# A change to a kernel

A Trainium2 kernel in raw Bass. Each change is traced through the code before it is run; then its result is given, and at the end why.

## The inputs

From the reference program:

~~~python
kernel_name = 'mk_seq_postln_d1_jaxref_r4_8657d5'
~~~

The reference program's inputs, by name, type and shape:

~~~text
L0_attn_x: float32 [1, 4096, 512]
L0_attn_w_qkv: float32 [512, 1536]
L0_attn_w_out: float32 [512, 512]
L0_attn_decay_param: float32 [16]
L0_ffn_gate_w: float32 [64, 512]
L0_ffn_gate_up_proj: float32 [64, 512, 384]
L0_ffn_down_proj: float32 [64, 192, 512]
L0_ffn_shared_gate_w: float32 [384, 512]
L0_ffn_shared_up_w: float32 [384, 512]
L0_ffn_shared_down_w: float32 [512, 384]
~~~

## The kernel

This version passes the check below. Parts that the changes do not touch are left out, as marked.

~~~python
from contextlib import ExitStack
import numpy as np
import concourse.bass as bass
from concourse import mybir
F32 = mybir.dt.float32
F32R = mybir.dt.float32r
BF16 = mybir.dt.bfloat16
U32 = mybir.dt.uint32
ALU = mybir.AluOpType
ACT = mybir.ActivationFunctionType
AX = mybir.AxisListType
P = 128
HEADS = 16
TOP_K = 6
CAP = 128
EPS_NORM = 1e-5
EPS_DEN = 1e-6
class Queue:
    def __init__(self, name, sem):
        self.name, self.sem, self.count, self.items, self.seen = name, sem, 0, [], {}
    def wait(self, *ticks):
        for tick in ticks:
            if tick is None:
                continue
            sem, value = tick
            if self.seen.get(id(sem), 0) < value:
                self.seen[id(sem)] = value
                self.items.append((None, sem, value))
    def do(self, make, *ticks):
        self.wait(*ticks)
        self.count += 1
        self.items.append((make, self.sem, 1))
        return self.sem, self.count
    def quiet(self, make, *ticks):
        self.wait(*ticks)
        self.items.append((make, None, 0))
    def dma(self, make, lane, *ticks):
        self.wait(*ticks)
        lane.count += 16
        self.items.append((make, lane.sem, 16))
        return lane.sem, lane.count
    def flush(self, engine):
        for make, sem, value in self.items:
            if make is None:
                engine.wait_ge(sem, value)
            elif sem is None:
                make()
            else:
                make().then_inc(sem, value)
class Lane:
    def __init__(self, sem):
        self.sem, self.count = sem, 0
class Ring:
    def __init__(self, buffers):
        self.buffers, self.left, self.n = buffers, [() for _ in buffers], 0
    def take(self):
        slot = self.n % len(self.buffers)
        self.n += 1
        left, self.left[slot] = self.left[slot], None
        assert left is not None, "the slot's last use has not been left"
        return slot, self.buffers[slot], left
    def leave(self, slot, *ticks):
        self.left[slot] = ticks
class Map:
    def __init__(self, nc, start, end):
        self.nc, self.at, self.end = nc, start, end
    def place(self, name, shape, dt=F32):
        size = int(np.prod(shape[1:])) * (2 if dt == BF16 else 4)
        offset = self.at
        self.at += (size + 31) // 32 * 32
        assert self.at <= self.end, (name, self.at, self.end)
        return self.nc.alloc_sbuf_tensor_at(name, shape, dt, offset=offset)
def build(nc, x, x_t, w_qkv, w_out, decay_param, gate_t, w_gu, w_down, sg_t, su_t, sd_t, out):
    T, D = x.shape
    E, _, GU = w_gu.shape
    I = GU // 2
    SI = sg_t.shape[1]
    BT = 512
    NB = T // BT
    NJ = BT // P
    NT = T // P
    KC = D // P
    SC = SI // P
    IH = I // 2
    SLOTS = E * CAP
    HW = D // HEADS
    TAIL = 2
    NW = 5
    assert SC < NJ and KC == NJ and SI == GU
    x1_dram = nc.dram_tensor("x1_rows", (T, D), F32, kind="Internal").ap()
    x1t_dram = nc.dram_tensor("x1_turned", (D, T), F32, kind="Internal").ap()
    acc_dram = nc.dram_tensor("acc_rows", (T, D), F32, kind="Internal").ap()
    table_dram = nc.dram_tensor("slot_table", (SLOTS, 2), U32, kind="Internal").ap()
    start, end = (nc.sbuf_base + 31) // 32 * 32, nc.sbuf_usable_end
    both = Map(nc, start, end)
# ... lines 96 to 103 left out
    att = Map(nc, both.at, end)
# ... lines 105 to 107 left out
    x_hi = [att.place(f"x_hi{i}", [P, KC, BT], F32R) for i in range(2)]
    x_lo = [att.place(f"x_lo{i}", [P, KC, BT], F32R) for i in range(2)]
    projected_end = att.at
    wout_hi = att.place("wout_hi", [P, KC, D], F32R)
    wout_lo = att.place("wout_lo", [P, KC, D], F32R)
    gate_sb = att.place("gate_sb", [P, KC, E])
    before = att.place("before", [P, P], BF16)
# ... lines 115 to 118 left out
    expert_no = att.place("expert_no", [P, E], BF16)
    decay = att.place("decay", [P, KC])
    xres = [att.place(f"xres{i}", [P, D]) for i in range(2)]
    e_sb = [att.place(f"e{i}", [P, BT]) for i in range(2)]
    relu_sb = [att.place("relu", [P, BT])]
    phi_k = att.place("phi_k", [P, BT])
    kv = att.place("kv", [P, BT])
    run_k = att.place("run_k", [P, BT])
    run_kv = att.place("run_kv", [P, BT])
    phi_q = att.place("phi_q", [P, BT])
    qk = [att.place(f"qk{i}", [P, BT]) for i in range(KC + 1)]
    state = att.place("state", [P, KC, 2])
    num = [att.place(f"num{i}", [P, BT]) for i in range(KC + 2)]
    att_hi = att.place("att_hi", [P, KC, BT], F32R)
    att_lo = att.place("att_lo", [P, KC, BT], F32R)
    rden = att.place("rden", [P, NJ, HEADS])
    rden_hi = att.place("rden_hi", [HEADS, BT], F32R)
    rden_lo = att.place("rden_lo", [HEADS, BT], F32R)
    x1_sb = [att.place(f"x1_{i}", [P, D]) for i in range(NJ)]
    x1t_sb = [att.place(f"x1t{i}", [P, KC, P]) for i in range(2)]
    neg_max = att.place("neg_max", [P, 1])
    e_route = att.place("e_route", [P, E])
    e_sum = att.place("e_sum", [P, 1])
# ... lines 142 to 146 left out
    chosen = [att.place(f"chosen{i}", [P, TOP_K, E], BF16) for i in range(2)]
    placed = att.place("placed", [P, TOP_K, E])
    place = att.place("place", [P, TOP_K])
    slot_of = att.place("slot_of", [P, NT, TOP_K], U32)
    pairs = att.place("pairs", [P, NT, TOP_K, 2], U32)
    exp = Map(nc, both.at, projected_end)
    sg_hi = exp.place("sg_hi", [P, KC, SI], F32R)
    sg_lo = exp.place("sg_lo", [P, KC, SI], F32R)
    su_hi = exp.place("su_hi", [P, KC, SI], F32R)
    su_lo = exp.place("su_lo", [P, KC, SI], F32R)
    sd_hi = exp.place("sd_hi", [P, SC, D], F32R)
    sd_lo = exp.place("sd_lo", [P, SC, D], F32R)
    x1t_stage = exp.place("x1t_stage", [P, KC, BT])
    x1t_hi = exp.place("x1t_hi", [P, KC, BT], F32R)
    x1t_lo = exp.place("x1t_lo", [P, KC, BT], F32R)
    hid_hi = exp.place("hid_hi", [P, SC, BT], F32R)
    hid_lo = exp.place("hid_lo", [P, SC, BT], F32R)
    tanh_s = exp.place("tanh_s", [P, BT])
    silu_s = exp.place("silu_s", [P, BT])
    hid_s = exp.place("hid_s", [P, BT])
    late = Map(nc, projected_end, end)
    shared_rows = [late.place(f"shared_rows{b}", [P, NJ, D]) for b in range(NB - TAIL)]
    wgu_buf += [late.place(f"wgu{i}", [P, KC, GU]) for i in range(2, NW)]
    wdn_buf += [late.place(f"wdn{i}", [IH, 2, D]) for i in range(2, NW)]
    xg = [late.place(f"xg{i}", [P, D]) for i in range(3)]
    xgt = [late.place(f"xgt{i}", [P, KC, P]) for i in range(2)]
# ... lines 173 to 176 left out
    hid_et = [late.place(f"hid_et{i}", [IH, 2, P]) for i in range(2)]
    fin_map = Map(nc, both.at - 2 * 4 * (KC * GU + 2 * D), both.at)
    fin_sb = [fin_map.place(f"fin{i}", [P, NJ, D]) for i in range(2)]
    print('MAP', start, end, both.at, projected_end, att.at, exp.at, late.at)
    ctx = ExitStack()
    with ctx:
        def sem(name):
            return ctx.enter_context(nc.semaphore(name))
        banks = [ctx.enter_context(nc.psum_tensor(f"bank{i}", [P, 512], F32)) for i in range(8)]
        PE = Queue("PE", sem("pe"))
        DVE = Queue("DVE", sem("dve"))
        SCA = Queue("ACT", sem("act"))
        POOL = Queue("POOL", sem("pool"))
        SP = Queue("SP", None)
        V, S, G, M, Y = nc.vector, nc.scalar, nc.gpsimd, nc.tensor, nc.sync
        last = {}
        def lanes(name, n):
            return [Lane(sem(f"{name}{i}")) for i in range(n)]
        def load(name, dst, src, *ticks):
            return SP.dma(lambda: Y.dma_start(dst, src), Lane(sem(f"ld_{name}")), *ticks)
        def split(hi, lo, src, t_src, *left):
            t_hi = SCA.do(lambda: S.copy(hi, src), t_src, *left)
            t_lo = DVE.do(lambda: V.tensor_tensor(lo, src, hi.bitcast(F32), ALU.subtract), t_hi, t_src, *left)
            return t_hi, t_lo
        def group(out_ap, products, *ticks):
            n = len(products)
            for i, (a, b) in enumerate(products):
                make = lambda a=a, b=b, i=i: M.matmul(out_ap, a, b, start=(i == 0), stop=(i == n - 1))
                PE.wait(*(ticks if i == 0 else ()))
                t = PE.do(make) if i == n - 1 else PE.quiet(make)
            return t
        def three(a_hi, a_lo, b_hi, b_lo):
            return [(a_hi, b_hi), (a_hi, b_lo), (a_lo, b_hi)]
        t = POOL.do(lambda: G.memset(ident[:, :], 0.0))
# ... lines 211 to 220 left out
        per_chunk = P // HW
        def head_mask(buf, rows_are_channels):
            t = POOL.do(lambda: G.memset(buf, 1.0))
            for sign, base in ((1, 0), (-1, HW - 1)):
# ... lines 225 to 248 left out
        wqkv_ready, wout_ready = {}, {}
        def stage_weights(key, src, hi, lo, ready):
            slot, buf, left = num_ring.take()
            shape = buf[:, :]
# ... lines 253 to 258 left out
        x_staged, x_ready, x_left = {}, {}, {}
        def load_x(b, k):
            slot, buf, left = x_ring.take()
            src = x_t[k * P:(k + 1) * P, b * BT:(b + 1) * BT]
            x_staged[b, k] = slot, buf, SP.dma(lambda: Y.dma_start(buf[:, :], src), x_lane[slot], *left)
# ... lines 264 to 271 left out
        PARTS = (1, 2, 0)
# ... lines 273 to 292 left out
        ps_proj = Ring(banks[0:3])
        e_ring, relu_ring, qk_ring = Ring(e_sb), Ring(relu_sb), Ring(qk)
        num_ready, qk_ready, state_tick = {}, {}, {}
        def project_group(b, c, n):
# ... lines 297 to 304 left out
            return slot, ps, mm
        def feature_map(dst, n, b, c, *dst_left):
            slot, ps, mm = project_group(b, c, n)
            es, e, e_left = e_ring.take()
            rs, r, r_left = relu_ring.take()
            te = SCA.do(lambda: S.activation(e[:, :], ps[:, :], ACT.Exp), mm, *e_left)
            tr = SCA.do(lambda: S.activation(r[:, :], ps[:, :], ACT.Relu), *r_left)
            ps_proj.leave(slot, tr)
            t = DVE.do(lambda: V.scalar_tensor_tensor(out=dst[:, :], in0=e[:, :], scalar=1.0, in1=r[:, :],
                                                      op0=ALU.min, op1=ALU.add), te, tr, *dst_left)
            e_ring.leave(es, t)
            relu_ring.leave(rs, t)
            return t, mm
        running = {}
        def project_k(b, c):
            running["k"], _ = feature_map(phi_k, 0, b, c, *last.get("phi_k", ()))
        def scan_k(b, c):
            dec = decay[:, c:c + 1].to_broadcast([P, BT])
            running["rk"] = DVE.do(lambda: V.tensor_tensor_scan(
                out=run_k[:, :], data0=dec, data1=phi_k[:, :], initial=state[:, c, 0:1],
                op0=ALU.mult, op1=ALU.add), running["k"], t_decay, t_state, state_tick.get(c), *last.get("run_k", ()))
        def project_v(b, c):
            running["v"] = project_group(b, c, 1)
        def scan_kv(b, c):
# ... lines 329 to 337 left out
            last["kv"] = (running["rkv"],)
        def project_q(b, c):
            t_q, mm_q = feature_map(phi_q, 2, b, c, *last.get("phi_q", ()))
            if c == KC - 1:
                x_left[b] = mm_q
            t_sk = SCA.do(lambda: S.copy(state[:, c, 0:1], run_k[:, BT - 1:BT]), running["rk"])
            t_skv = SCA.do(lambda: S.copy(state[:, c, 1:2], run_kv[:, BT - 1:BT]), running["rkv"])
            state_tick[c] = t_skv
            qs, qkb, q_left = qk_ring.take()
            t_qk = DVE.do(lambda: V.tensor_tensor(qkb[:, :], phi_q[:, :], run_k[:, :], ALU.mult), t_q, *q_left)
            ns, nm, n_left = num_ring.take()
            t_num = POOL.do(lambda: G.tensor_tensor(nm[:, :], phi_q[:, :], run_kv[:, :], ALU.mult),
                            t_q, running["rkv"], *n_left)
            last["run_k"] = (t_qk, t_sk)
            last["run_kv"] = (t_num, t_skv)
            last["phi_q"] = (t_qk, t_num)
            qk_ready[b, c] = (qs, qkb, t_qk)
            num_ready[b, c] = (ns, nm, t_num)
# ... lines 356 to 372 left out
        def turn_rden(b):
            slot, ps, left = ps_send.take()
            PE.wait(den_tick[b], t_ident, *left)
            for j in range(NJ):
                make = lambda j=j: M.transpose(ps[0:HEADS, j * P:(j + 1) * P], rden[:, j, :], ident[:, :])
# ... lines 378 to 390 left out
        def split_att():
            b, c, ns, nm, t = att_open.pop(0)
            att_ready[b, c] = split(att_hi[:, c, :], att_lo[:, c, :], nm[:, :], t, att_left.get(b - 1))
            num_ring.leave(ns, *att_ready[b, c])
        xres_ring, xres_lane, xres_ready = Ring(xres), lanes("xres_lane", len(xres)), {}
        def load_xres(b, j):
            slot, buf, left = xres_ring.take()
            row = b * BT + j * P
            t = SP.dma(lambda: Y.dma_start(buf[:, :], x[row:row + P, :]), xres_lane[slot], *left)
            xres_ready[b, j] = (slot, buf, t)
        norms = [0]
        def norm(buf, t_src):
            i = norms[0] % 2
            norms[0] += 1
            t = DVE.do(lambda: V.bn_stats(stats[:, :], buf), t_src, *last.get("stats", ()))
            t_mv = DVE.do(lambda: V.bn_aggr(mv[i][:, :], stats[:, :]), t, *last.get(f"mv{i}", ()))
            last["stats"] = (t_mv,)
            t = POOL.do(lambda: G.tensor_scalar(rstd[i][:, :], mv[i][:, 1:2], EPS_NORM, None, ALU.add),
                        t_mv, *last.get(f"mv{i}", ()))
            t_r = POOL.do(lambda: G.tensor_tensor(rstd[i][:, :], rstd[i][:, :], minus_half[:, :], ALU.pow), t, t_half)
            def apply():
                t = DVE.do(lambda: V.tensor_scalar(buf, buf, mv[i][:, 0:1], rstd[i][:, 0:1],
                                                   ALU.subtract, ALU.mult), t_r, t_mv)
                last[f"mv{i}"] = (t,)
                return t
            return apply
# ... lines 417 to 445 left out
        x1t_ring, x1t_lane, x1t_stored = Ring(x1t_sb), lanes("x1t_lane", len(x1t_sb)), {}
# ... lines 447 to 498 left out
        def count_before(b, j):
            i = b * NJ + j
            cs, ch, t_c, t_w = routing[b, j]
            PE.wait(t_c, t_before, *last.get("ps_count", ()))
            for k in range(TOP_K):
                make = lambda k=k: M.matmul(ps_count[:, 0:E], before[:, :], ch[:, k, :],
# ... lines 505 to 515 left out
            t_pl = DVE.do(lambda: V.tensor_reduce(place[:, :], placed[:, :, :], AX.X, ALU.add), t_p, *last.get("place", ()))
# ... lines 517 to 521 left out
        def count_rest(b, j):
            cs, ch, t_p, t_slot, t_w = routing[b, j]
            PE.wait(t_p)
            for k in range(TOP_K):
                make = lambda k=k: M.matmul(ps_count[:, 0:E], not_before[:, :], ch[:, k, :],
# ... lines 527 to 537 left out
        w_ready, w_left = {}, {}
        def load_expert(e, *ticks):
            s = e % NW
            SP.dma(lambda: Y.dma_start(wgu_buf[s][:, :, :], w_gu[e].rearrange("(k p) n -> p k n", p=P)), w_lane[s],
                   w_left.get(e - NW), *ticks)
            w_ready[e] = SP.dma(lambda: Y.dma_start(wdn_buf[s][:, :, :],
                                                    w_down[e].rearrange("(h p) n -> p h n", p=IH)), w_lane[s])
        OUT = {(2, 1): (1, 0), (3, 0): (1, 1), (3, 2): (1, 2), (0, 1): (2, 3)}
        DIVIDE = {(1, 0): 0, (1, 1): 1, (1, 2): 2, (2, 0): 3}
        def mix_piece(it, c, at):
            if (c, at) in DIVIDE and 0 <= it - 1 < NB:
                divide(it - 1, DIVIDE[c, at])
            if (c, at) in OUT:
                back, j = OUT[c, at]
                if 0 <= it - back < NB:
                    out_project(it - back, j)
            if c == 0 and 0 <= it - 1 < NB:
                if at < 2:
                    sum_heads(it - 1, range(at * NJ // 2, (at + 1) * NJ // 2))
        def attention_step(it, c):
            working = it < NB
            n = it * KC + c - 2 * KC
            tile = (n // KC, n % KC) if 0 <= n < NT else None
            n -= 1
            before_tile = (n // KC, n % KC) if 0 <= n < NT else None
            if before_tile:
                choose(*before_tile)
            if it + 1 < NB:
                split_x(it + 1, c)
                ahead = (it + 1) * KC + c + 2
                if ahead < NB * KC:
                    load_x(ahead // KC, ahead % KC)
            if working:
                project_k(it, c)
            while att_open:
                split_att()
            mix_piece(it, c, 0)
            if before_tile:
                count_before(*before_tile)
            if working:
                project_v(it, c)
                scan_k(it, c)
            if before_tile:
                place_choices(*before_tile)
            while att_open:
                split_att()
            if tile:
                turn(*tile)
            if working:
                scan_kv(it, c)
            while x1_open:
                store_x1()
            mix_piece(it, c, 1)
            if working:
                project_q(it, c)
            while att_open:
                split_att()
            if c == 0 and 0 <= it - 1 < NB:
                turn_rden(it - 1)
            if before_tile:
                count_rest(*before_tile)
            if tile:
                score_experts(*tile)
            mix_piece(it, c, 2)
            if before_tile:
                scatter_choices(*before_tile)
            if 0 <= it - 1 < NB:
                for j in {1: (0, 1), 2: (2,), 3: (3,)}.get(c, ()):
                    load_xres(it - 1, j)
        for it in range(NB):
            for c in range(KC):
                attention_step(it, c)
        load_expert(0)
        load_expert(1)
        projected = (x_left[NB - 1], (DVE.sem, DVE.count), (SCA.sem, SCA.count))
        shared_lane = lanes("shared_lane", 1)[0]
        shared_w = {}
        def split_shared(name, src, hi, lo, n):
            view = x1t_stage[:, :, :].rearrange("p k t -> p (k t)")[:, 0:n * src.shape[2]].rearrange("p (k t) -> p k t", k=n)
            t = SP.dma(lambda: Y.dma_start(view, src), shared_lane, *projected, *last.get("x1t_stage", ()))
            SCA.wait(*projected)
            DVE.wait(*projected)
            last["x1t_stage"] = shared_w[name] = split(hi[:, :, :], lo[:, :, :], view, t)
        ps_up, ps_down = Ring(banks[0:2]), Ring(banks[2:3])
        x1t_split, hid_ready, rows_ready = {}, {}, {}
        def shared_load(b):
            src = x1t_dram.rearrange("(k p) t -> p k t", p=P)[:, :, b * BT:(b + 1) * BT]
            t = SP.dma(lambda: Y.dma_start(x1t_stage[:, :, :], src), shared_lane,
                       *[x1t_stored[b, j] for j in range(NJ)], *last["x1t_stage"])
            x1t_split[b] = t
        def shared_split(b):
            ticks = []
            for k in range(KC):
                ticks += split(x1t_hi[:, k, :], x1t_lo[:, k, :], x1t_stage[:, k, :], x1t_split[b], *last.get("x1t_hi", ()))
            last["x1t_stage"] = x1t_split[b] = tuple(ticks)
        def shared_up(b, c):
            cols = slice(c * P, (c + 1) * P)
            gs, psg, g_left = ps_up.take()
            products = []
            for k in range(KC):
                products += three(sg_hi[:, k, cols], sg_lo[:, k, cols], x1t_hi[:, k, :], x1t_lo[:, k, :])
            mm_g = group(psg[:, :], products, *shared_w["g"], *x1t_split[b], *g_left)
            t = SCA.do(lambda: S.activation(tanh_s[:, :], psg[:, :], ACT.Tanh, scale=0.5), mm_g, *last.get("tanh_s", ()))
            t_silu = DVE.do(lambda: V.scalar_tensor_tensor(out=silu_s[:, :], in0=tanh_s[:, :], scalar=1.0, in1=psg[:, :],
                                                           op0=ALU.add, op1=ALU.mult), t, *last.get("silu_s", ()))
            last["tanh_s"] = (t_silu,)
            ps_up.leave(gs, t_silu)
            yield
            us, psu, u_left = ps_up.take()
            products = []
            for k in range(KC):
                products += three(su_hi[:, k, cols], su_lo[:, k, cols], x1t_hi[:, k, :], x1t_lo[:, k, :])
            mm_u = group(psu[:, :], products, *shared_w["u"], *u_left)
            if c == SC - 1:
                last["x1t_hi"] = (mm_u,)
            t = DVE.do(lambda: V.scalar_tensor_tensor(out=hid_s[:, :], in0=silu_s[:, :], scalar=0.5, in1=psu[:, :],
                                                      op0=ALU.mult, op1=ALU.mult), t_silu, mm_u, *last.get("hid_s", ()))
            last["silu_s"] = (t,)
            ps_up.leave(us, t)
            hid_ready[b, c] = split(hid_hi[:, c, :], hid_lo[:, c, :], hid_s[:, :], t, *last.get("hid_hi", ()))
            last["hid_s"] = hid_ready[b, c]
            yield
        def shared_down(b, j):
            tok = slice(j * P, (j + 1) * P)
            slot, ps, left = ps_down.take()
            products = []
            for c in range(SC):
                products += three(hid_hi[:, c, tok], hid_lo[:, c, tok], sd_hi[:, c, :], sd_lo[:, c, :])
            mm = group(ps[:, :], products, *shared_w["d"], *[t for c in range(SC) for t in hid_ready[b, c]], *left)
            if j == NJ - 1:
                last["hid_hi"] = (mm,)
            if b < NB - TAIL:
                t = SCA.do(lambda: S.copy(shared_rows[b][:, j, :], ps[:, :]), mm)
                ps_down.leave(slot, t)
                rows_ready[b, j] = (shared_rows[b][:, j, :], t, None)
            else:
                rows_ready[b, j] = (ps[:, :], mm, slot)
        def shared_units():
            shared_load(0)
            for b in range(NB):
                shared_split(b)
                if b + 1 < NB:
                    shared_load(b + 1)
                for c in range(SC):
                    yield from shared_up(b, c)
                for j in range(NJ):
                    shared_down(b, j)
                    if b >= NB - TAIL:
                        finish_tile(b, j)
                    if j % 2:
                        yield
        UNITS = 2 * SC + NJ // 2
        fin_lane, fin_out = lanes("fin_lane", 2), lanes("fin_out", 2)
        fin_in, written, normed = {}, {}, {}
        def finish_load(b):
            src = acc_dram[b * BT:(b + 1) * BT, :].rearrange("(j p) d -> p j d", p=P)
            fin_in[b] = SP.dma(lambda: Y.dma_start(fin_sb[b % 2][:, :, :], src), fin_lane[b % 2],
                               added[0], w_left[E - 1], w_left[E - 2], written.get(b - 2))
        def finish_tile(b, j):
            if b not in fin_in:
                finish_load(b)
            z = fin_sb[b % 2][:, j, :]
            rows, t_rows, slot = rows_ready[b, j]
            t = DVE.do(lambda: V.tensor_tensor(z, rows, z, ALU.add), fin_in[b], t_rows)
            if slot is not None:
                ps_down.leave(slot, t)
            normed[b, j] = norm(z, t)()
            if j == NJ - 1:
                dst = out[b * BT:(b + 1) * BT, :].rearrange("(j p) d -> p j d", p=P)
                written[b] = SP.dma(lambda: Y.dma_start(dst, fin_sb[b % 2][:, :, :]), fin_out[b % 2],
                                    *[normed[b, i] for i in range(NJ)])
        split_shared("g", sg_t.rearrange("(k p) n -> p k n", p=P), sg_hi, sg_lo, KC)
        units = shared_units()
        for c in range(KC):
            attention_step(NB, c)
            if c == 0:
                split_shared("u", su_t.rearrange("(k p) n -> p k n", p=P), su_hi, su_lo, KC)
            if c == 1:
                split_shared("d", sd_t.rearrange("(k p) n -> p k n", p=P), sd_hi, sd_lo, SC)
        done_units = 0
        for c in range(KC):
            attention_step(NB + 1, c)
        attention_step(NB + 2, 0)
        attention_end = tuple((q.sem, q.count) for q in (PE, DVE, SCA, POOL))
        table_in = load("table_in", table_sb[:, :, :], table_v, scattered[-1], table_empty)
        ps_xg, ps_gu, ps_ht, ps_eo = Ring(banks[3:4]), Ring(banks[4:6]), Ring(banks[6:7]), Ring(banks[7:8])
        xg_ring, xgt_ring, eo_ring = Ring(xg), Ring(xgt), Ring(eo)
        hid_e_ring, hid_et_ring = Ring(hid_e), Ring(hid_et)
        xg_lane, add_lane = lanes("xg_lane", len(xg)), Lane(sem("add_lane"))
        xg_ready, xgt_ready, hid_e_ready, added = {}, {}, {}, [None]
        def gather(e):
            slot, buf, left = xg_ring.take()
            t = POOL.dma(lambda: G.indirect_dma_start(
                buf[:, :], None, x1_dram, bass.IndirectOffsetOnAxis(table_sb[:, e, 0:1], 0),
                bounds_check=T - 1, oob_is_err=False), xg_lane[slot], table_in, *left)
            xg_ready[e] = (slot, buf, t)
        def turn_rows(e):
            gs, buf, t_g = xg_ready[e]
            ps_slot, ps, left = ps_xg.take()
            PE.wait(t_g, *left)
            for k in range(KC):
                make = lambda k=k: M.transpose(ps[:, k * P:(k + 1) * P], buf[:, k * P:(k + 1) * P], ident[:, :])
# ... lines 740 to 761 left out
        def turn_hidden(e):
            hs, h, t_h = hid_e_ready[e]
            slot, ps, left = ps_ht.take()
            PE.wait(t_h, *left)
            for k in range(2):
                make = lambda k=k: M.transpose(ps[0:IH, k * P:(k + 1) * P], h[:, k * IH:(k + 1) * IH], ident[:, :])
# ... lines 768 to 773 left out
        def down(e, ts, ht, t):
            slot, ps, left = ps_eo.take()
            w = wdn_buf[e % NW]
            mm = group(ps[:, :], [(ht[:, k, :], w[:, k, :]) for k in range(2)], t, *left)
            hid_et_ring.leave(ts, mm)
            w_left[e] = mm
            es, eob, e_left = eo_ring.take()
            t = SCA.do(lambda: S.activation(eob[:, :], ps[:, :], ACT.Copy, scale=table_sb[:, e, 1:2].bitcast(F32)),
                       mm, table_in, *e_left)
            ps_eo.leave(slot, t)
            return es, eob, t
        def add_rows(e, es, eob, t):
            a = POOL.dma(lambda: G.indirect_dma_start(
                acc_dram, bass.IndirectOffsetOnAxis(table_sb[:, e, 0:1], 0), eob[:, :], None,
                bounds_check=T - 1, oob_is_err=False, compute_op=ALU.add), add_lane, t, added[0])
            added[0] = a
            eo_ring.leave(es, a)
        for q in (SP, PE, DVE, SCA, POOL):
            q.wait(*attention_end)
        POOL.wait(*x1_stored)
        for e in range(2, NW):
            load_expert(e)
        for _ in range(UNITS):
            next(units)
            done_units += 1
        AHEAD = len(xg)
        for e in range(AHEAD - 1):
            gather(e)
        turn_rows(0)
        pending = turned = None
        total = (NB - TAIL) * UNITS
        for e in range(E):
            if e + AHEAD - 1 < E:
                gather(e + AHEAD - 1)
# ... lines 808 to 813 left out
                pending = (e - 1, *down(e - 1, *turned))
                if e - 1 + NW < E:
                    load_expert(e - 1 + NW)
            while done_units < total and (done_units - UNITS) * E < (e + 1) * (total - UNITS):
                next(units)
                done_units += 1
            turned = turn_hidden(e)
        add_rows(*pending)
        add_rows(E - 1, *down(E - 1, *turned))
        for b in range(NB - TAIL):
            finish_load(b) if b not in fin_in else None
            for j in range(NJ):
                finish_tile(b, j)
        for _ in units:
            pass
        SP.wait(*[written[b] for b in range(NB - 2, NB)])
        block = ctx.enter_context(nc.Block())
        @block.sync
        def _(eng):
            SP.flush(eng)
        @block.scalar
        def _(eng):
            SCA.flush(eng)
        @block.vector
        def _(eng):
            DVE.flush(eng)
        @block.gpsimd
        def _(eng):
            POOL.flush(eng)
        @block.tensor
        def _(eng):
            PE.flush(eng)
def kernel(**inputs):
# ... lines 847 to 850 left out
    B, T, D = x.shape
    rows = x.reshape(B * T, D)
# ... lines 853 to 861 left out
    aps = {name: nc.dram_tensor(name, v.shape, mybir.dt.from_np(v.dtype), kind="ExternalInput").ap()
           for name, v in arrays.items()}
    out = nc.dram_tensor("out", (B * T, D), F32, kind="ExternalOutput").ap()
# ... lines 865 to 868 left out
~~~

## The check

Each version is built for the chip and then run in the instruction-level simulator with its race detector on. The run must end, and the outputs must be finite and agree with the reference within bounds. A version can fail by a data race, a semaphore race, a deadlock, NaN or inf, wrong values, a read of memory that it has not written, or a refusal by the build. The simulator fills memory that was never written with NaN and refuses most reads of bytes that still belong to an earlier tile.

## Change 1, to the kernel above

~~~diff
--- before.py
+++ after.py
@@ -84,9 +84,9 @@
     IH = I // 2
     SLOTS = E * CAP
     HW = D // HEADS
-    TAIL = 2
+    TAIL = 4
     NW = 5
-    assert SC < NJ and KC == NJ and SI == GU
+    assert SC < NJ and KC == NJ and SI == GU and NB % 2 == 0
     x1_dram = nc.dram_tensor("x1_rows", (T, D), F32, kind="Internal").ap()
     x1t_dram = nc.dram_tensor("x1_turned", (D, T), F32, kind="Internal").ap()
     acc_dram = nc.dram_tensor("acc_rows", (T, D), F32, kind="Internal").ap()
@@ -108,6 +108,14 @@
     x_hi = [att.place(f"x_hi{i}", [P, KC, BT], F32R) for i in range(2)]
     x_lo = [att.place(f"x_lo{i}", [P, KC, BT], F32R) for i in range(2)]
     projected_end = att.at
+    e_sb = [att.place(f"e{i}", [P, BT]) for i in range(2)]
+    relu_sb = [att.place("relu", [P, BT])]
+    phi_k = att.place("phi_k", [P, BT])
+    kv = att.place("kv", [P, BT])
+    run_k = att.place("run_k", [P, BT])
+    run_kv = att.place("run_kv", [P, BT])
+    phi_q = att.place("phi_q", [P, BT])
+    qk = [att.place(f"qk{i}", [P, BT]) for i in range(KC + 1)]
     wout_hi = att.place("wout_hi", [P, KC, D], F32R)
     wout_lo = att.place("wout_lo", [P, KC, D], F32R)
     gate_sb = att.place("gate_sb", [P, KC, E])
@@ -119,14 +127,6 @@
     expert_no = att.place("expert_no", [P, E], BF16)
     decay = att.place("decay", [P, KC])
     xres = [att.place(f"xres{i}", [P, D]) for i in range(2)]
-    e_sb = [att.place(f"e{i}", [P, BT]) for i in range(2)]
-    relu_sb = [att.place("relu", [P, BT])]
-    phi_k = att.place("phi_k", [P, BT])
-    kv = att.place("kv", [P, BT])
-    run_k = att.place("run_k", [P, BT])
-    run_kv = att.place("run_kv", [P, BT])
-    phi_q = att.place("phi_q", [P, BT])
-    qk = [att.place(f"qk{i}", [P, BT]) for i in range(KC + 1)]
     state = att.place("state", [P, KC, 2])
     num = [att.place(f"num{i}", [P, BT]) for i in range(KC + 2)]
     att_hi = att.place("att_hi", [P, KC, BT], F32R)
@@ -134,8 +134,6 @@
     rden = att.place("rden", [P, NJ, HEADS])
     rden_hi = att.place("rden_hi", [HEADS, BT], F32R)
     rden_lo = att.place("rden_lo", [HEADS, BT], F32R)
-    x1_sb = [att.place(f"x1_{i}", [P, D]) for i in range(NJ)]
-    x1t_sb = [att.place(f"x1t{i}", [P, KC, P]) for i in range(2)]
     neg_max = att.place("neg_max", [P, 1])
     e_route = att.place("e_route", [P, E])
     e_sum = att.place("e_sum", [P, 1])
@@ -147,25 +145,33 @@
     chosen = [att.place(f"chosen{i}", [P, TOP_K, E], BF16) for i in range(2)]
     placed = att.place("placed", [P, TOP_K, E])
     place = att.place("place", [P, TOP_K])
+    kept_from = att.at
+    x1_sb = [att.place(f"x1_{i}", [P, D]) for i in range(NJ)]
+    x1t_sb = [att.place(f"x1t{i}", [P, KC, P]) for i in range(2)]
     slot_of = att.place("slot_of", [P, NT, TOP_K], U32)
     pairs = att.place("pairs", [P, NT, TOP_K, 2], U32)
-    exp = Map(nc, both.at, projected_end)
-    sg_hi = exp.place("sg_hi", [P, KC, SI], F32R)
-    sg_lo = exp.place("sg_lo", [P, KC, SI], F32R)
-    su_hi = exp.place("su_hi", [P, KC, SI], F32R)
-    su_lo = exp.place("su_lo", [P, KC, SI], F32R)
-    sd_hi = exp.place("sd_hi", [P, SC, D], F32R)
-    sd_lo = exp.place("sd_lo", [P, SC, D], F32R)
-    x1t_stage = exp.place("x1t_stage", [P, KC, BT])
-    x1t_hi = exp.place("x1t_hi", [P, KC, BT], F32R)
-    x1t_lo = exp.place("x1t_lo", [P, KC, BT], F32R)
-    hid_hi = exp.place("hid_hi", [P, SC, BT], F32R)
-    hid_lo = exp.place("hid_lo", [P, SC, BT], F32R)
-    tanh_s = exp.place("tanh_s", [P, BT])
-    silu_s = exp.place("silu_s", [P, BT])
-    hid_s = exp.place("hid_s", [P, BT])
-    late = Map(nc, projected_end, end)
+    chunk = 3 * KC * P * 4
+    half = KC * BT * 4
+    hi_at, lo_at = both.at, both.at + KC * chunk
+    x_at = lo_at + KC * chunk + 2 * BT * 4
+    sg_hi = Map(nc, hi_at, hi_at + chunk).place("sg_hi", [P, KC, SI], F32R)
+    sg_lo = Map(nc, lo_at, lo_at + chunk).place("sg_lo", [P, KC, SI], F32R)
+    su_hi = Map(nc, hi_at + chunk, hi_at + 2 * chunk).place("su_hi", [P, KC, SI], F32R)
+    su_lo = Map(nc, lo_at + chunk, lo_at + 2 * chunk).place("su_lo", [P, KC, SI], F32R)
+    sd_hi = Map(nc, hi_at + 2 * chunk, hi_at + 3 * chunk).place("sd_hi", [P, SC, D], F32R)
+    sd_lo = Map(nc, lo_at + 2 * chunk, lo_at + 3 * chunk).place("sd_lo", [P, SC, D], F32R)
+    x1t_stage = Map(nc, x_at, x_at + half).place("x1t_stage", [P, KC, BT])
+    x1t_hi = Map(nc, x_at + 2 * half, x_at + 3 * half).place("x1t_hi", [P, KC, BT], F32R)
+    x1t_lo = Map(nc, x_at + half, x_at + 2 * half).place("x1t_lo", [P, KC, BT], F32R)
+    hid_hi = Map(nc, x_at + 3 * half, x_at + 4 * half).place("hid_hi", [P, SC, BT], F32R)
+    hid_lo = Map(nc, hi_at + 3 * chunk, lo_at).place("hid_lo", [P, SC, BT], F32R)
+    rest = Map(nc, lo_at + 3 * chunk, lo_at + 4 * chunk)
+    tanh_s = rest.place("tanh_s", [P, BT])
+    silu_s = rest.place("silu_s", [P, BT])
+    hid_s = rest.place("hid_s", [P, BT])
+    late = Map(nc, projected_end, kept_from)
     shared_rows = [late.place(f"shared_rows{b}", [P, NJ, D]) for b in range(NB - TAIL)]
+    late_weights_at = late.at
     wgu_buf += [late.place(f"wgu{i}", [P, KC, GU]) for i in range(2, NW)]
     wdn_buf += [late.place(f"wdn{i}", [IH, 2, D]) for i in range(2, NW)]
     xg = [late.place(f"xg{i}", [P, D]) for i in range(3)]
@@ -177,7 +183,8 @@
     hid_et = [late.place(f"hid_et{i}", [IH, 2, P]) for i in range(2)]
     fin_map = Map(nc, both.at - 2 * 4 * (KC * GU + 2 * D), both.at)
     fin_sb = [fin_map.place(f"fin{i}", [P, NJ, D]) for i in range(2)]
-    print('MAP', start, end, both.at, projected_end, att.at, exp.at, late.at)
+    fin_map = Map(nc, late_weights_at, late_weights_at + (NW - 2) * 4 * (KC * GU + 2 * D))
+    fin_sb += [fin_map.place(f"fin{i}", [P, NJ, D]) for i in range(2, NW)]
     ctx = ExitStack()
     with ctx:
         def sem(name):
@@ -315,6 +322,7 @@
             e_ring.leave(es, t)
             relu_ring.leave(rs, t)
             return t, mm
+        projected = {}
         running = {}
         def project_k(b, c):
             running["k"], _ = feature_map(phi_k, 0, b, c, *last.get("phi_k", ()))
@@ -338,6 +346,7 @@
             last["kv"] = (running["rkv"],)
         def project_q(b, c):
             t_q, mm_q = feature_map(phi_q, 2, b, c, *last.get("phi_q", ()))
+            projected[b, c] = mm_q
             if c == KC - 1:
                 x_left[b] = mm_q
             t_sk = SCA.do(lambda: S.copy(state[:, c, 0:1], run_k[:, BT - 1:BT]), running["rk"])
@@ -542,7 +551,93 @@
                    w_left.get(e - NW), *ticks)
             w_ready[e] = SP.dma(lambda: Y.dma_start(wdn_buf[s][:, :, :],
                                                     w_down[e].rearrange("(h p) n -> p h n", p=IH)), w_lane[s])
-        OUT = {(2, 1): (1, 0), (3, 0): (1, 1), (3, 2): (1, 2), (0, 1): (2, 3)}
+        shared_lane = lanes("shared_lane", 1)[0]
+        shared_w = {}
+        def load_shared(name, src):
+            n = src.shape[1]
+            view = x1t_stage[:, :, :].rearrange("p k t -> p (k t)")[:, 0:n * src.shape[2]].rearrange("p (k t) -> p k t", k=n)
+            t = SP.dma(lambda: Y.dma_start(view, src), shared_lane, x_left[NB - 2], *last.get("x1t_stage", ()))
+            shared_w[name] = view, t
+        def split_shared(name, hi, lo, c):
+            view, t = shared_w[name]
+            last["x1t_stage"] = shared_w[name] = split(hi[:, :, :], lo[:, :, :], view, t, projected[NB - 1, c])
+        x1t_split, hid_ready, rows_ready = {}, {}, {}
+        def shared_load(b):
+            src = x1t_dram.rearrange("(k p) t -> p k t", p=P)[:, :, b * BT:(b + 1) * BT]
+            t = SP.dma(lambda: Y.dma_start(x1t_stage[:, :, :], src), shared_lane,
+                       *[x1t_stored[b, j] for j in range(NJ)], *last["x1t_stage"])
+            x1t_split[b] = t
+        def shared_split(b):
+            ticks = []
+            SCA.wait(x_left[NB - 1])
+            DVE.wait(x_left[NB - 1])
+            for k in range(KC):
+                ticks += split(x1t_hi[:, k, :], x1t_lo[:, k, :], x1t_stage[:, k, :], x1t_split[b], *last.get("x1t_hi", ()))
+            last["x1t_stage"] = x1t_split[b] = tuple(ticks)
+        def shared_up(b, c):
+            cols = slice(c * P, (c + 1) * P)
+            gs, psg, g_left = ps_proj.take()
+            products = []
+            for k in range(KC):
+                products += three(sg_hi[:, k, cols], sg_lo[:, k, cols], x1t_hi[:, k, :], x1t_lo[:, k, :])
+            mm_g = group(psg[:, :], products, *shared_w["g"], *x1t_split[b], *g_left)
+            t = SCA.do(lambda: S.activation(tanh_s[:, :], psg[:, :], ACT.Tanh, scale=0.5), mm_g, *last.get("tanh_s", ()))
+            t_silu = DVE.do(lambda: V.scalar_tensor_tensor(out=silu_s[:, :], in0=tanh_s[:, :], scalar=1.0, in1=psg[:, :],
+                                                           op0=ALU.add, op1=ALU.mult), t, *last.get("silu_s", ()))
+            last["tanh_s"] = (t_silu,)
+            ps_proj.leave(gs, t_silu)
+            yield
+            us, psu, u_left = ps_proj.take()
+            products = []
+            for k in range(KC):
+                products += three(su_hi[:, k, cols], su_lo[:, k, cols], x1t_hi[:, k, :], x1t_lo[:, k, :])
+            mm_u = group(psu[:, :], products, *shared_w["u"], *u_left)
+            if c == SC - 1:
+                last["x1t_hi"] = (mm_u,)
+            t = DVE.do(lambda: V.scalar_tensor_tensor(out=hid_s[:, :], in0=silu_s[:, :], scalar=0.5, in1=psu[:, :],
+                                                      op0=ALU.mult, op1=ALU.mult), t_silu, mm_u, *last.get("hid_s", ()))
+            last["silu_s"] = (t,)
+            ps_proj.leave(us, t)
+            hid_ready[b, c] = split(hid_hi[:, c, :], hid_lo[:, c, :], hid_s[:, :], t, *last.get("hid_hi", ()))
+            last["hid_s"] = hid_ready[b, c]
+            yield
+        def shared_down(b, j):
+            tok = slice(j * P, (j + 1) * P)
+            slot, ps, left = ps_proj.take()
+            products = []
+            for c in range(SC):
+                products += three(hid_hi[:, c, tok], hid_lo[:, c, tok], sd_hi[:, c, :], sd_lo[:, c, :])
+            mm = group(ps[:, :], products, *shared_w["d"], *[t for c in range(SC) for t in hid_ready[b, c]], *left)
+            if j == NJ - 1:
+                last["hid_hi"] = (mm,)
+            if b < NB - TAIL:
+                t = SCA.do(lambda: S.copy(shared_rows[b][:, j, :], ps[:, :]), mm, *rows_free)
+                ps_proj.leave(slot, t)
+                rows_ready[b, j] = (shared_rows[b][:, j, :], t, None)
+            else:
+                rows_ready[b, j] = (ps[:, :], mm, slot)
+        def shared_units():
+            shared_split(0)
+            for b in range(NB):
+                if b + 1 < NB:
+                    shared_load(b + 1)
+                for c in range(SC):
+                    yield from shared_up(b, c)
+                if b + 1 < NB:
+                    shared_split(b + 1)
+                for j in range(NJ):
+                    shared_down(b, j)
+                    if b >= NB - TAIL:
+                        finish_tile(b, j)
+                    if j % 2:
+                        yield
+        UNITS = 2 * SC + NJ // 2
+        units = shared_units()
+        done_units = [0]
+        def fill():
+            next(units)
+            done_units[0] += 1
+        OUT = {(2, 2): (1, 0), (3, 0): (1, 1), (3, 2): (1, 2), (0, 1): (2, 3)}
         DIVIDE = {(1, 0): 0, (1, 1): 1, (1, 2): 2, (2, 0): 3}
         def mix_piece(it, c, at):
             if (c, at) in DIVIDE and 0 <= it - 1 < NB:
@@ -569,13 +664,16 @@
                     load_x(ahead // KC, ahead % KC)
             if working:
                 project_k(it, c)
+            else:
+                fill()
             while att_open:
                 split_att()
             mix_piece(it, c, 0)
+            if working:
+                project_v(it, c)
             if before_tile:
                 count_before(*before_tile)
             if working:
-                project_v(it, c)
                 scan_k(it, c)
             if before_tile:
                 place_choices(*before_tile)
@@ -590,6 +688,8 @@
             mix_piece(it, c, 1)
             if working:
                 project_q(it, c)
+            else:
+                fill()
             while att_open:
                 split_att()
             if c == 0 and 0 <= it - 1 < NB:
@@ -604,127 +704,69 @@
             if 0 <= it - 1 < NB:
                 for j in {1: (0, 1), 2: (2,), 3: (3,)}.get(c, ()):
                     load_xres(it - 1, j)
+        fin_lane, fin_out = lanes("fin_lane", NW), lanes("fin_out", NJ // 2 * NW)
+        fin_buf, added, written, written_of, open_norms, to_load = {}, [None], [], {}, [], []
+        fin_ring = Ring(fin_sb)
+        def finish_load(b):
+            slot, buf, left = fin_ring.take()
+            src = acc_dram[b * BT:(b + 1) * BT, :].rearrange("(j p) d -> p j d", p=P)
+            t = SP.dma(lambda: Y.dma_start(buf[:, :, :], src), fin_lane[slot], added[0], w_left[E - 1], *left)
+            fin_buf[b] = slot, buf, t
+        def finish_tile(b, j):
+            slot, buf, t_in = fin_buf[b]
+            z = buf[:, j, :]
+            rows, t_rows, rows_slot = rows_ready[b, j]
+            t = DVE.do(lambda: V.tensor_tensor(z, rows, z, ALU.add), t_in, t_rows)
+            if rows_slot is not None:
+                ps_proj.leave(rows_slot, t)
+            open_norms.append((b, j, norm(z, t)))
+            if len(open_norms) > 1:
+                finish_norm()
+        def finish_norm():
+            b, j, apply = open_norms.pop(0)
+            slot, buf, t_in = fin_buf[b]
+            t = apply()
+            if j % 2:
+                dst = out[b * BT + (j - 1) * P:b * BT + (j + 1) * P, :].rearrange("(j p) d -> p j d", p=P)
+                w = SP.dma(lambda: Y.dma_start(dst, buf[:, j - 1:j + 1, :]), fin_out[NJ // 2 * slot + j // 2], t)
+                written.append(w)
+                written_of.setdefault(b, []).append(w)
+                if j == NJ - 1:
+                    fin_ring.leave(slot, *written_of.pop(b), w)
+                    if to_load:
+                        finish_load(to_load.pop(0))
+        shared_src = {"g": sg_t.rearrange("(k p) n -> p k n", p=P), "u": su_t.rearrange("(k p) n -> p k n", p=P),
+                      "d": sd_t.rearrange("(k p) n -> p k n", p=P)}
         for it in range(NB):
             for c in range(KC):
                 attention_step(it, c)
+                if it == NB - 1:
+                    if c == 0:
+                        load_shared("g", shared_src["g"])
+                    if c == 1:
+                        split_shared("g", sg_hi, sg_lo, 0)
+                        load_shared("u", shared_src["u"])
+                    if c == 2:
+                        split_shared("u", su_hi, su_lo, 1)
+                        load_shared("d", shared_src["d"])
+                    if c == 3:
+                        split_shared("d", sd_hi, sd_lo, 2)
+                        shared_load(0)
         load_expert(0)
         load_expert(1)
-        projected = (x_left[NB - 1], (DVE.sem, DVE.count), (SCA.sem, SCA.count))
-        shared_lane = lanes("shared_lane", 1)[0]
-        shared_w = {}
-        def split_shared(name, src, hi, lo, n):
-            view = x1t_stage[:, :, :].rearrange("p k t -> p (k t)")[:, 0:n * src.shape[2]].rearrange("p (k t) -> p k t", k=n)
-            t = SP.dma(lambda: Y.dma_start(view, src), shared_lane, *projected, *last.get("x1t_stage", ()))
-            SCA.wait(*projected)
-            DVE.wait(*projected)
-            last["x1t_stage"] = shared_w[name] = split(hi[:, :, :], lo[:, :, :], view, t)
-        ps_up, ps_down = Ring(banks[0:2]), Ring(banks[2:3])
-        x1t_split, hid_ready, rows_ready = {}, {}, {}
-        def shared_load(b):
-            src = x1t_dram.rearrange("(k p) t -> p k t", p=P)[:, :, b * BT:(b + 1) * BT]
-            t = SP.dma(lambda: Y.dma_start(x1t_stage[:, :, :], src), shared_lane,
-                       *[x1t_stored[b, j] for j in range(NJ)], *last["x1t_stage"])
-            x1t_split[b] = t
-        def shared_split(b):
-            ticks = []
-            for k in range(KC):
-                ticks += split(x1t_hi[:, k, :], x1t_lo[:, k, :], x1t_stage[:, k, :], x1t_split[b], *last.get("x1t_hi", ()))
-            last["x1t_stage"] = x1t_split[b] = tuple(ticks)
-        def shared_up(b, c):
-            cols = slice(c * P, (c + 1) * P)
-            gs, psg, g_left = ps_up.take()
-            products = []
-            for k in range(KC):
-                products += three(sg_hi[:, k, cols], sg_lo[:, k, cols], x1t_hi[:, k, :], x1t_lo[:, k, :])
-            mm_g = group(psg[:, :], products, *shared_w["g"], *x1t_split[b], *g_left)
-            t = SCA.do(lambda: S.activation(tanh_s[:, :], psg[:, :], ACT.Tanh, scale=0.5), mm_g, *last.get("tanh_s", ()))
-            t_silu = DVE.do(lambda: V.scalar_tensor_tensor(out=silu_s[:, :], in0=tanh_s[:, :], scalar=1.0, in1=psg[:, :],
-                                                           op0=ALU.add, op1=ALU.mult), t, *last.get("silu_s", ()))
-            last["tanh_s"] = (t_silu,)
-            ps_up.leave(gs, t_silu)
-            yield
-            us, psu, u_left = ps_up.take()
-            products = []
-            for k in range(KC):
-                products += three(su_hi[:, k, cols], su_lo[:, k, cols], x1t_hi[:, k, :], x1t_lo[:, k, :])
-            mm_u = group(psu[:, :], products, *shared_w["u"], *u_left)
-            if c == SC - 1:
-                last["x1t_hi"] = (mm_u,)
-            t = DVE.do(lambda: V.scalar_tensor_tensor(out=hid_s[:, :], in0=silu_s[:, :], scalar=0.5, in1=psu[:, :],
-                                                      op0=ALU.mult, op1=ALU.mult), t_silu, mm_u, *last.get("hid_s", ()))
-            last["silu_s"] = (t,)
-            ps_up.leave(us, t)
-            hid_ready[b, c] = split(hid_hi[:, c, :], hid_lo[:, c, :], hid_s[:, :], t, *last.get("hid_hi", ()))
-            last["hid_s"] = hid_ready[b, c]
-            yield
-        def shared_down(b, j):
-            tok = slice(j * P, (j + 1) * P)
-            slot, ps, left = ps_down.take()
-            products = []
-            for c in range(SC):
-                products += three(hid_hi[:, c, tok], hid_lo[:, c, tok], sd_hi[:, c, :], sd_lo[:, c, :])
-            mm = group(ps[:, :], products, *shared_w["d"], *[t for c in range(SC) for t in hid_ready[b, c]], *left)
-            if j == NJ - 1:
-                last["hid_hi"] = (mm,)
-            if b < NB - TAIL:
-                t = SCA.do(lambda: S.copy(shared_rows[b][:, j, :], ps[:, :]), mm)
-                ps_down.leave(slot, t)
-                rows_ready[b, j] = (shared_rows[b][:, j, :], t, None)
-            else:
-                rows_ready[b, j] = (ps[:, :], mm, slot)
-        def shared_units():
-            shared_load(0)
-            for b in range(NB):
-                shared_split(b)
-                if b + 1 < NB:
-                    shared_load(b + 1)
-                for c in range(SC):
-                    yield from shared_up(b, c)
-                for j in range(NJ):
-                    shared_down(b, j)
-                    if b >= NB - TAIL:
-                        finish_tile(b, j)
-                    if j % 2:
-                        yield
-        UNITS = 2 * SC + NJ // 2
-        fin_lane, fin_out = lanes("fin_lane", 2), lanes("fin_out", 2)
-        fin_in, written, normed = {}, {}, {}
-        def finish_load(b):
-            src = acc_dram[b * BT:(b + 1) * BT, :].rearrange("(j p) d -> p j d", p=P)
-            fin_in[b] = SP.dma(lambda: Y.dma_start(fin_sb[b % 2][:, :, :], src), fin_lane[b % 2],
-                               added[0], w_left[E - 1], w_left[E - 2], written.get(b - 2))
-        def finish_tile(b, j):
-            if b not in fin_in:
-                finish_load(b)
-            z = fin_sb[b % 2][:, j, :]
-            rows, t_rows, slot = rows_ready[b, j]
-            t = DVE.do(lambda: V.tensor_tensor(z, rows, z, ALU.add), fin_in[b], t_rows)
-            if slot is not None:
-                ps_down.leave(slot, t)
-            normed[b, j] = norm(z, t)()
-            if j == NJ - 1:
-                dst = out[b * BT:(b + 1) * BT, :].rearrange("(j p) d -> p j d", p=P)
-                written[b] = SP.dma(lambda: Y.dma_start(dst, fin_sb[b % 2][:, :, :]), fin_out[b % 2],
-                                    *[normed[b, i] for i in range(NJ)])
-        split_shared("g", sg_t.rearrange("(k p) n -> p k n", p=P), sg_hi, sg_lo, KC)
-        units = shared_units()
-        for c in range(KC):
-            attention_step(NB, c)
-            if c == 0:
-                split_shared("u", su_t.rearrange("(k p) n -> p k n", p=P), su_hi, su_lo, KC)
-            if c == 1:
-                split_shared("d", sd_t.rearrange("(k p) n -> p k n", p=P), sd_hi, sd_lo, SC)
-        done_units = 0
-        for c in range(KC):
-            attention_step(NB + 1, c)
+        rows_free = tuple((q.sem, q.count) for q in (DVE, SCA, POOL))
+        for it in (NB, NB + 1):
+            for c in range(KC):
+                attention_step(it, c)
         attention_step(NB + 2, 0)
         attention_end = tuple((q.sem, q.count) for q in (PE, DVE, SCA, POOL))
+        rows_free = attention_end
         table_in = load("table_in", table_sb[:, :, :], table_v, scattered[-1], table_empty)
         ps_xg, ps_gu, ps_ht, ps_eo = Ring(banks[3:4]), Ring(banks[4:6]), Ring(banks[6:7]), Ring(banks[7:8])
         xg_ring, xgt_ring, eo_ring = Ring(xg), Ring(xgt), Ring(eo)
         hid_e_ring, hid_et_ring = Ring(hid_e), Ring(hid_et)
         xg_lane, add_lane = lanes("xg_lane", len(xg)), Lane(sem("add_lane"))
-        xg_ready, xgt_ready, hid_e_ready, added = {}, {}, {}, [None]
+        xg_ready, xgt_ready, hid_e_ready = {}, {}, {}
         def gather(e):
             slot, buf, left = xg_ring.take()
             t = POOL.dma(lambda: G.indirect_dma_start(
@@ -794,14 +836,13 @@
         for e in range(2, NW):
             load_expert(e)
         for _ in range(UNITS):
-            next(units)
-            done_units += 1
+            fill()
         AHEAD = len(xg)
         for e in range(AHEAD - 1):
             gather(e)
         turn_rows(0)
         pending = turned = None
-        total = (NB - TAIL) * UNITS
+        total, before_units = (NB - TAIL) * UNITS, done_units[0]
         for e in range(E):
             if e + AHEAD - 1 < E:
                 gather(e + AHEAD - 1)
@@ -814,19 +855,24 @@
                 pending = (e - 1, *down(e - 1, *turned))
                 if e - 1 + NW < E:
                     load_expert(e - 1 + NW)
-            while done_units < total and (done_units - UNITS) * E < (e + 1) * (total - UNITS):
-                next(units)
-                done_units += 1
+            while done_units[0] < total and (done_units[0] - before_units) * E < (e + 1) * (total - before_units):
+                fill()
             turned = turn_hidden(e)
         add_rows(*pending)
         add_rows(E - 1, *down(E - 1, *turned))
-        for b in range(NB - TAIL):
-            finish_load(b) if b not in fin_in else None
-            for j in range(NJ):
-                finish_tile(b, j)
-        for _ in units:
-            pass
-        SP.wait(*[written[b] for b in range(NB - 2, NB)])
+        early = [(b, j) for b in range(NB - TAIL) for j in range(NJ)]
+        order = [b for i in range(TAIL) for b in (NB - TAIL + i, i)]
+        assert TAIL * 2 == NB
+        for b in order[0:NW]:
+            finish_load(b)
+        to_load.extend(order[NW:])
+        for i in range(TAIL * UNITS):
+            fill()
+            if i % 2:
+                finish_tile(*early.pop(0))
+        while open_norms:
+            finish_norm()
+        SP.wait(*written)
         block = ctx.enter_context(nc.Block())
         @block.sync
         def _(eng):
~~~

### Trace

1. The diff in order.
 - `TAIL = 4`, and the assert gains `NB % 2 == 0`.
 - `e_sb`, `relu_sb`, `phi_k`, `kv`, `run_k`, `run_kv`, `phi_q`, `qk` move directly behind `projected_end`. `x1_sb` and `x1t_sb` move behind `kept_from`.
 - The `exp` map becomes fixed addresses (`hi_at`, `lo_at`, `x_at`). `late` now ends at `kept_from`.
 - `fin_sb` grows from 2 to `NW` = 5; three lie at `late_weights_at`.
 - `projected` becomes a dict of PE ticks.
 - The shared-expert functions move earlier and use `ps_proj` (banks 0..2) instead of `ps_up`/`ps_down`. `load_shared` and `split_shared` are separated. `shared_split(b + 1)` precedes the downs of b.
 - `fill()` enters non-working steps, `OUT` moves one piece, and `project_v` moves before `count_before`.
 - The finish gets a ring, deferred norms, `to_load`, and lanes `fin_lane` (5) and `fin_out` (10).
 - `rows_free` is new; the final loop mixes fills with early tiles.

2. Sizes. `KC == NJ` gives D = 512. `assert TAIL * 2 == NB` needs NB = 8. SC < 4 must hold; with SC = 3, SI = 384 and `chunk` = 3*4*128*4 = 6144 bytes. `sg_hi` is 4*384*4 = 6144 and `sd_hi` is 3*512*4 = 6144: both fit exactly. `hid_hi` takes 6144 of 8192; `hid_lo` takes 6144 between `hi_at+3*chunk` and `lo_at`. `rest` holds 3*2048 = 6144. `fin2..4` takes 24576 of 3*4*2560 = 30720. These `Map` asserts hold.

3. Does `late` fit below `kept_from`? It starts with 4*8192 = 32768 of rows and 30720 of weights, then xg, xgt and unseen entries. The other side also contains unseen lines and terms in E, so the total cannot be formed.

4. Which live bytes do the new weight addresses cover? x_hi0 is at `x_at`, x_hi1 at +half, x_lo0 at +2half, x_lo1 at +3half, if lines 105 to 107 hold 2*KC*chunk plus two BT rows, as the arithmetic assumes. Those lines are left out, as is `split_x`. With parity b % 2, block 7 uses the odd slots. `x1t_stage` is x_hi0, last read by block 6, and `load_shared` waits `x_left[NB - 2]`. x1t_lo (x_hi1), x1t_hi (x_lo0) and hid_hi (x_lo1) are written after `SCA.wait(x_left[NB - 1])` and `DVE.wait(x_left[NB - 1])`.

5. Chunk overwrites. sg takes chunk 0 of hi and lo, after `projected[7, 0]` = `mm_q`. Within one c, the k and v groups are earlier on PE, and the Trainium skill states that matmuls complete in program order. su waits `projected[7, 1]`, sd waits `projected[7, 2]`. hid_lo and tanh_s take chunk 3 and come after x_left[7]. This is sound when wqkv is laid out by c. `stage_weights` and `project_group` are left out, so that layout is not shown.

6. Staging and its one lane. g is loaded after step (7,0) and split after (7,1); u's load waits `last["x1t_stage"]`, the split ticks of g. d's load waits those of u, and `shared_load(0)` those of d. Each split waits the DMA tick, so the next +16 on `shared_lane` cannot arrive while the former value is still awaited. View size: `n = src.shape[1]`, 4*384 or 3*512 = 1536 elements out of 2048. `shared_w` holds split ticks for all three before the first fill.

7. Count the fills. UNITS = 8. Steps NB and NB+1 give 16, step NB+2 gives 2: 18. Fill 1 is `shared_split(0)`, with its load issued. Fills 7, 8 do the downs of block 0; 15, 16 those of block 1; 17, 18 begin block 2. Then eight more: 26 = `before_units`. The expert loop ends at (done-26)*E >= E*6, so 32. The last loop runs 32 more, total 64 = 8*8 yields: `next(units)` never runs out.

8. Shared rows during attention. Which buffers do rows 0 and 1 cover? Offsets 0..16384 from projected_end are e0, e1, relu, phi_k, kv, run_k, run_kv, phi_q, exactly eight of 2048. The printed writers and readers are SCA, DVE and POOL ops of it <= 7, and `rows_free` names those three counts after that loop. `scan_kv` is partly left out. qk starts at 16384, so sum_heads at it = 8 keeps it. Rows 2 and 3 cover qk and 6144 bytes of wout_hi; their first downs are fills 23 and 31, after `rows_free = attention_end`, which includes PE.

9. Late weights 2..4 are loaded after SP waits `attention_end`. Could a DMA still read overwritten bytes? The store sources x1_sb, x1t_sb, slot_of and pairs lie above `kept_from`, outside `late`.

10. `ps_proj` in mixed use. Each up leaves its slot before its yield (`ps_proj.leave(gs, t_silu)`, `leave(us, t)`). A down leaves by the SCA copy, or through `finish_tile` called immediately. PE waits `*left` on each take, so a bank is not rewritten while SCA or DVE reads it. In up, DVE reads psg after tanh's tick t, so the two do not meet in the bank. Banks 3..7 are separate from these.

11. x1t sources. Block b's unit calls shared_load(b+1): blocks 1, 2, 3 at fills 1, 9, 17. Tile (it-2, c) is turned in step it, so blocks up to 6 are turned before NB+1 and block 7 in NB+1. The dict entries exist. The early split of b+1 waits `last["x1t_hi"]` = the last mm_u of b; hid_hi of b+1 waits the last down of b.

12. `OUT` (2,1) to (2,2). store_x1 runs before both places, and load_xres(…, 2) follows both in the step, so the xres ring sees the same order. Divide 0 was at (1,0). out_project's body is left out. `project_v` before `count_before` uses a different ring from ps_count.

13. The finish ring. order = 4,0,5,1,6,2,7,3. Slots 0..4 receive 4,0,5,1,6. Tiles run (0,0), (0,1), (0,2), (4,0), (4,1), (4,2), (4,3), (0,3). Pushing (0,3) applies (4,3), leaves slot 0, and loads block 2 there. At i = 9, (1,0) applies (0,3), leaves slot 1, loads block 7. At i = 15 block 5 leaves slot 2 and block 3 loads. First uses: (2,0) at i = 17, (3,0) at 25, (7,0) at 30, all after their loads. The take assert never fires.

14. Deferred norm. norm(n) uses mv[n%2], whose earlier apply (n-2) has already been recorded, since at most one norm stays open. The pair store waits the odd tile's apply; the even one precedes it on the same FIFO. `fin_out` index 2*slot + j//2 is distinct; reuse passes through `fin_ring.leave` with both writes. All of `written` is waited at the end.

15. Do fins overwrite weights still being read? `finish_load` waits `w_left[E - 1]`, a later PE tick than every other expert matmul, and `added[0]`, final by then. E - 2 is covered by PE order.

16. Deadlock: every tick passed is created earlier in the build, so waits only point backward. The dict `projected` is filled in project_q before it is read.

17. Weighing. No printed line yields a fault. The riskiest new access is the write of sg/su/sd over the wqkv chunks while block 7 still projects; it is closed by `projected[NB - 1, c]` if the unseen layout is by c. Next comes rows 0 and 1 over the scan buffers, closed by `*rows_free`. The remaining doubt is that layout and the space below `kept_from`. The forecast is a pass.

Verdict before the run: it passes the check (chance of passing: 82 in 100).

### Result

The version passed the check.

## Why change 1 passed

A near version failed with a semaphore race:

~~~text
SemaphoreRace: SP (I-830) waits for semaphore $139 fin_out0 >= 48, which can be met by SP (I-809) (incremented it to 48) and also by SP (I-815) (incremented it to 64): on hardware the wait may pass after either.
~~~

From that version to this one:

~~~diff
--- before.py
+++ after.py
@@ -705,6 +705,6 @@
                 for j in {1: (0, 1), 2: (2,), 3: (3,)}.get(c, ()):
                     load_xres(it - 1, j)
-        fin_lane, fin_out = lanes("fin_lane", NW), lanes("fin_out", NW)
-        fin_buf, added, written, open_norms, to_load = {}, [None], [], [], []
+        fin_lane, fin_out = lanes("fin_lane", NW), lanes("fin_out", NJ // 2 * NW)
+        fin_buf, added, written, written_of, open_norms, to_load = {}, [None], [], {}, [], []
         fin_ring = Ring(fin_sb)
         def finish_load(b):
@@ -729,8 +729,9 @@
             if j % 2:
                 dst = out[b * BT + (j - 1) * P:b * BT + (j + 1) * P, :].rearrange("(j p) d -> p j d", p=P)
-                w = SP.dma(lambda: Y.dma_start(dst, buf[:, j - 1:j + 1, :]), fin_out[slot], t)
+                w = SP.dma(lambda: Y.dma_start(dst, buf[:, j - 1:j + 1, :]), fin_out[NJ // 2 * slot + j // 2], t)
                 written.append(w)
+                written_of.setdefault(b, []).append(w)
                 if j == NJ - 1:
-                    fin_ring.leave(slot, w)
+                    fin_ring.leave(slot, *written_of.pop(b), w)
                     if to_load:
                         finish_load(to_load.pop(0))
~~~

The easiest break is the output stores' semaphores. Each block now stores two pairs, at j = 1 and j = 3, and the second does not wait for the first to land; DMAs in flight together do not finish in a fixed order.

In the near version both used `fin_out[slot]`. Slot 0 holds block 4, then block 2, so `fin_out0` counts 16, 32, then 48, 64. `fin_ring.leave(slot, w)` made the reload wait for 32. `SP.wait(*written)` then waited for 48 with block 2's second store already issued. The message says I-809 or I-815 can meet it. These are likely block 2's two stores and I-830 the closing wait.

The passing version uses `fin_out[NJ // 2 * slot + j // 2]`: ten lanes, one store in flight on each. Lane 0 counts 16 for block 4 and 32 for block 2. `fin_ring.leave(slot, *written_of.pop(b), w)` makes the reload wait for 16 on both lanes, so no later store joins an awaited count, and neither half of the buffer is overwritten while it is being read.

The rule comes from the message; the Trainium skill's DMA page agrees, asking for one semaphore per in-flight slot.

The trace in hindsight. The forecast was right. Step 14 decided it: "`fin_out` index 2*slot + j//2 is distinct; reuse passes through `fin_ring.leave` with both writes." It did not count the closing waits, which are 32 on the lanes used twice (slots 0, 1 and 2) and 16 on the others.

The recount agrees: 26 fills before the expert loop, 64 in all, and reloads of blocks 2, 7 and 3 into slots 0, 1 and 2.

Steps 4 and 5 rested on the left-out x and wqkv layout, step 3 on a space total it could not form, and steps 8 and 12 partly on unseen bodies. The build settles the space. The run leaves the layouts unrefuted in the simulator; nothing was run on a chip.

To carry over. When one store per buffer is split into several that do not wait for each other to land, give each store that can be in flight its own semaphore, or wait on a shared one only for the count that includes every store issued on it so far, and make the buffer's next use wait for all of them. Count the final waits as well as the reuse waits.
